# A change to a kernel

A Trainium2 kernel in Tile for eight cores. Each change is traced through the code before it is run; then its result is given, and at the end why.

## The inputs

From the reference program:

~~~python
kernel_name = 'mk_conv_preact_d2_conv_nhwc768_r4_ce2305'
~~~

The reference program's inputs, by name, type and shape, before any split over the cores:

~~~text
x: bfloat16 [64, 14, 14, 192]
L0_conv_qkv_w: bfloat16 [576, 192]
L0_conv_qkv_b: bfloat16 [576]
L0_conv_rel_pos_h: bfloat16 [27, 16]
L0_conv_rel_pos_w: bfloat16 [27, 16]
L0_conv_proj_w: bfloat16 [192, 192]
L0_conv_proj_b: bfloat16 [192]
L1_conv_qkv_w: bfloat16 [192, 576]
L1_conv_qkv_b: bfloat16 [576]
L1_conv_proj_w: bfloat16 [192, 192]
L1_conv_proj_b: bfloat16 [192]
L1_conv_rel_pos_h: bfloat16 [63, 16]
L1_conv_rel_pos_w: bfloat16 [63, 16]
~~~

## The kernel

This version passes the check below.

~~~python
from contextlib import ExitStack
import ml_dtypes
import numpy as np
import concourse.bass as bass
from concourse import mybir
BF = mybir.dt.bfloat16
F32 = mybir.dt.float32
ALU = mybir.AluOpType
ACTF = mybir.ActivationFunctionType
C = 192
T = 196
NIMG = 8
WIN = 76.0
LMIN = 1e-30
GRP = 4
XE = 316
TILE_HEADS = [(0,), (0, 1), (1,), (1, 2), (2,)]
TILE_BLOCK = [0, 1, 3, 4, 6]
TILE_TOK = [0, 128, 60, 188, 120]
def input_shard_spec():
    return {"x": (("core_a", "core_b", "hbm"), None, None, None)}
def const_tables():
    b = np.zeros((128, 128 + 84 + 1024 + 640), np.float32)
    b[:, 0:128] = np.eye(128)
    s78 = b[:, 128:212].reshape(128, 6, 14)
    sel = b[:, 212:1236].reshape(128, 4, 256)
    oh = b[:, 1236:1876]
    for j in range(6):
        for k in range(13):
            s78[13 * j + k, j, k] = 1.0
    for tri in range(4):
        sel[3 * tri + 2, tri, 8:8 + T] = -1.0
    t = np.arange(T)
    for j in range(3):
        for k in range(13):
            oh[48 + 13 * j + k, j * T:(j + 1) * T] = t // 14 == 13 - k
            oh[87 + 13 * j + k, j * T:(j + 1) * T] = t % 14 == 13 - k
    oh[126, 0:T] = -1.0
    oh[127, T:2 * T] = -1.0
    f = np.zeros((128, 96 + 6 + 6 + 7), np.float32)
    p = np.arange(128)
    f[:96, 0:96] = p[:96, None] // 6 == p[None, :96] // 6
    f[:96, 96:102] = p[:96, None] // 16 == np.arange(6)[None]
    f[:, 102:108] = 0.25 * f[:, 96:102]
    for blk, (lo, hi) in enumerate(((0, 128), (0, 68), (68, 128), (0, 128), (0, 8), (8, 128), (0, 76))):
        f[lo:hi, 108 + blk] = 1.0
    return b.astype(ml_dtypes.bfloat16), f
def fview(ap, off, dims):
    return bass.AP(ap.tensor, ap.offset + off, [list(ap.ap[0])] + [list(d) for d in dims])
def kernel(tc, ins, outs):
    nc = tc.nc
    with ExitStack() as st:
        _kernel(tc, nc, st, ins, outs)
def _kernel(tc, nc, st, ins, outs):
    V, S, P, PE, SP = nc.vector, nc.scalar, nc.gpsimd, nc.tensor, nc.sync
    cpool = st.enter_context(tc.sbuf_pool(name="const", bufs=1))
    ptpool = st.enter_context(tc.sbuf_pool(name="pt", bufs=2))
    wpool = st.enter_context(tc.sbuf_pool(name="work", bufs=2))
    ps_s = st.enter_context(tc.psum_pool(name="ps_s", bufs=4))
    ps_o = st.enter_context(tc.psum_pool(name="ps_o", bufs=1))
    ps_m = st.enter_context(tc.psum_pool(name="ps_m", bufs=3))
    def ct(shape, dt, name):
        return cpool.tile(shape, dt, name=name)
    x, out = ins["x"], outs[0]
    tb, tf = const_tables()
    dcb = nc.inline_tensor(tb.view(np.uint8), name="tb").bitcast(BF)
    dcf = nc.inline_tensor(tf.view(np.uint8), name="tf").bitcast(F32)
    cb = ct([128, 1236], BF, "cb")
    cf = ct([128, 115], F32, "cf")
    oh = ct([128, 640], BF, "oh")
    ident = cb[:, 0:128]
    S78 = cb[0:78, 128:212]
    sel = cb[:, 212:1236].rearrange("p (a b) -> p a b", a=4)
    G, m6, m6q, m7 = cf[0:96, 0:96], cf[0:96, 96:102], cf[0:96, 102:108], cf[:, 108:115]
    Kp = [ct([128, 2, 2, GRP, 640], BF, f"Kp{g}") for g in range(2)]
    xall = ct([98, NIMG, 2, C], BF, "xall")
    xin = [xall[:, i] for i in range(NIMG)]
    ylast = ct([98, 2 * C + 2], BF, "ylast")
    V.memset(ylast[:, 2 * C:], 0.0)
    xv = x.rearrange("b h w c -> b (h w) c").rearrange("b (p k) c -> b p k c", k=2)
    w0q = ct([96, 6, C], BF, "w0q")
    w0p = ct([96, 2, C], BF, "w0p")
    wS = [ct([97, 2, 3 * C], BF, f"wS{l}") for l in range(2)]
    wP = [ct([97, 2, C], BF, f"wP{l}") for l in range(2)]
    rp = ct([27, 4, 16], BF, "rp")
    xg = x.rearrange("b h w c -> b (h w) c").rearrange("b (p k) c -> p b (k c)", k=2)
    xa = xall[:].rearrange("p b k c -> p b (k c)")
    S.dma_start(out=cb[:, 0:212], in_=dcb[:, 0:212])
    SP.dma_start(out=xa[:, 0:2], in_=xg[:, 0:2])
    S.dma_start(out=xa[:, 2:GRP], in_=xg[:, 2:GRP])
    SP.dma_start(out=w0q[:], in_=ins["L0_conv_qkv_w"].rearrange("(a p) c -> p a c", p=96))
    S.dma_start(out=cf[:], in_=dcf[:])
    for k, nm in enumerate(("h", "w")):
        for l in range(2):
            (SP, S)[k].dma_start(out=rp[:, 2 * l + k, :], in_=ins[f"L{l}_conv_rel_pos_{nm}"][0:27, :])
    S.dma_start(out=oh[:], in_=dcb[:, 1236:1876])
    SP.dma_start(out=wS[0][96:97, 0, :], in_=ins["L0_conv_qkv_b"][:].unsqueeze(0))
    SP.dma_start(out=cb[:, 212:1236], in_=dcb[:, 212:1236])
    S.dma_start(out=w0p[:], in_=ins["L0_conv_proj_w"].rearrange("(a p) c -> p a c", p=96))
    S.dma_start(out=wP[0][96:97, 0, :], in_=ins["L0_conv_proj_b"][:].unsqueeze(0))
    def late_loads():
        SP.dma_start(out=xa[:, GRP:], in_=xg[:, GRP:])
        SP.dma_start(out=wS[1][0:96], in_=ins["L1_conv_qkv_w"].rearrange("(a p) c -> p a c", p=96))
        SP.dma_start(out=wP[1][0:96], in_=ins["L1_conv_proj_w"].rearrange("(a p) c -> p a c", p=96))
        P.dma_start(out=wS[1][96:97, 0, :], in_=ins["L1_conv_qkv_b"][:].unsqueeze(0))
        P.dma_start(out=wP[1][96:97, 0, :], in_=ins["L1_conv_proj_b"][:].unsqueeze(0))
        SP.dma_start(out=Kp[1][:].rearrange("p a b c d -> p (a b c) d"),
                     in_=oh[:].unsqueeze(1).to_broadcast([128, 16, 640]))
    mhalf = ct([96, 8], F32, "mhalf")
    V.memset(mhalf[:], -0.5)
    ones = ct([128, 98], BF, "ones")
    V.memset(ones[:], 1.0)
    nset = 2
    xh = [[ct([97, 2, XE], BF, f"xh{g}_{i}") for i in range(GRP)] for g in range(nset)]
    Tq = ct([96, 2, GRP, T], BF, "Tq")
    Tk = ct([96, 2, GRP, T], BF, "Tk")
    aTq = ct([96, 2, GRP, T], BF, "aTq")
    relS = ct([78, 2, 2, GRP, T], BF, "relS")
    cB = [ct([96, 2, 6, 14], BF, f"cB{n}") for n in range(GRP)]
    lm = ct([128, 2 * NIMG], F32, "lm")
    Qp = [ct([128, 4, GRP, T], BF, f"Qp{g}") for g in range(nset)]
    Vp = [[ct([128, 7, 4, 17], BF, f"Vp{g}_{i}") for i in range(GRP)] for g in range(nset)]
    OT = [ct([97, 2, T], BF, f"OT{i}") for i in range(2)]
    xT = [[ct([96, 2, T], BF, f"xT{l}_{i}") for i in range(NIMG)] for l in range(2)]
    MT = [ct([128, T], BF, f"MT{i}") for i in range(4)]
    Mb = [ct([128, 2, 128], BF, f"M{i}") for i in range(2)]
    for i in range(GRP):
        P.memset(xh[0][i][96:97, 0, :], 1.0)
    def presets():
        for g in range(nset):
            for i in range(GRP):
                if g:
                    P.memset(xh[g][i][96:97, 0, :], 1.0)
                P.tensor_copy(out=Vp[g][i][:, :, :, 16], in_=m7.unsqueeze(2).to_broadcast([128, 7, 4]))
            P.memset(Mb[g][:], 0.0)
            P.memset(OT[g][96:97, 0, :], 1.0)
    def preset_k():
        for i in range(GRP):
            (S.copy if i < 2 else P.tensor_copy)(out=Kp[0][:, i // 2, i % 2], in_=oh[:].unsqueeze(1).to_broadcast([128, 4, 640]))
    W6 = [[ct([96, 14, 78], BF, f"W6_{l}{k}") for k in range(2)] for l in range(2)]
    def weights0():
        for ci in range(2):
            pw = ps_m.tile([96, 576], BF, name="pw", tag="m")
            for a in range(6):
                PE.transpose(pw[:, a * 96:(a + 1) * 96], w0q[:, a, ci * 96:(ci + 1) * 96], ident[0:96, 0:96])
            V.tensor_copy(out=wS[0][0:96, ci, :], in_=pw[:])
        pw = ps_m.tile([96, 2, C], BF, name="pwp", tag="m")
        for ci in range(2):
            for a in range(2):
                PE.transpose(pw[:, ci, a * 96:(a + 1) * 96], w0p[:, a, ci * 96:(ci + 1) * 96], ident[0:96, 0:96])
        V.tensor_copy(out=wP[0][0:96], in_=pw[:])
    def relweights():
        rep = ct([27, 4, 6, 16], BF, "rep")
        V.tensor_copy(out=rep[:], in_=rp[:].unsqueeze(2).to_broadcast([27, 4, 6, 16]))
        pr = ps_m.tile([96, 4, 28], BF, name="pr", tag="m")
        for k in range(4):
            PE.transpose(pr[:, k, 0:27], rep[:, k].rearrange("p a b -> p (a b)"), ident[0:27, 0:27])
        R = ct([96, 4, 28], F32, "R")
        V.tensor_copy(out=R[:, :, 0:27], in_=pr[:, :, 0:27])
        D = ct([96, 4, 14, 13], F32, "D")
        for k in range(4):
            V.tensor_tensor(out=D[:, k], in0=fview(R[:, k], 0, [[1, 14], [1, 13]]),
                            in1=fview(R[:, k], 13, [[1, 14], [0, 13]]), op=ALU.subtract)
        for l in range(2):
            if l == 1:
                yield
            for k in range(2):
                eng = V if (l == 0 and k == 0) else P
                d = D[:, 2 * l + k]
                for a in range(0, 14, 7):
                    eng.tensor_tensor(
                        out=fview(W6[l][k][:], a * 78, [[78, 7], [13, 6], [1, 13]]),
                        in0=fview(d, a * 13, [[13, 7], [0, 6], [1, 13]]),
                        in1=fview(m6, 0, [[0, 7], [1, 6], [0, 13]]), op=ALU.mult)
    def prep_a(l, i):
        if l == 0:
            pt = ps_m.tile([96, 2, T], BF, name="pxt", tag="m")
            for k in range(2):
                for ci in range(2):
                    PE.transpose(pt[:, ci, k * 98:(k + 1) * 98], xin[i][:, k, ci * 96:(ci + 1) * 96],
                                 ident[0:98, 0:98])
            (S.copy if i in (1, 3) else V.tensor_copy)(out=fview(xT[0][i][:], 0, [[T, 2], [1, 2], [2, 98]]),
                          in_=pt[:].rearrange("p a (k t) -> p a k t", k=2))
    def prep_b(l, stt):
        sv = stt[:].rearrange("p a b s -> p (a b) s")
        me, v0, mo, v1 = (sv[:, :, q] for q in (1, 2, 4, 5))
        w = wpool.tile([96, 8, 8], F32, name="gnw")
        rr = wpool.tile([96, 2, 8], F32, name="gnr")
        V.tensor_add(out=rr[:, 0, :], in0=me, in1=mo)
        V.tensor_add(out=w[:, 0, :], in0=v0, in1=v1)
        V.tensor_mul(out=w[:, 1, :], in0=me, in1=me)
        V.tensor_mul(out=w[:, 2, :], in0=mo, in1=mo)
        V.tensor_add(out=w[:, 1, :], in0=w[:, 1, :], in1=w[:, 2, :])
        V.tensor_scalar(out=w[:, 1, :], in0=w[:, 1, :], scalar1=98.0, scalar2=None, op0=ALU.mult)
        V.tensor_add(out=rr[:, 1, :], in0=w[:, 0, :], in1=w[:, 1, :])
        return rr, w
    def prep_b2(rr, w):
        pg = ps_m.tile([96, 16], F32, name="pg", tag="m")
        PE.matmul(pg[:], G, rr[:].rearrange("p a b -> p (a b)"), start=True, stop=True)
        gs = wpool.tile([96, 2, 8], F32, name="gns")
        V.tensor_copy(out=gs[:].rearrange("p a b -> p (a b)"), in_=pg[:])
        mr = wpool.tile([96, 2, 8], F32, name="gmr")
        V.tensor_scalar(out=mr[:, 0, :], in0=gs[:, 0, :], scalar1=1.0 / 12.0, scalar2=None, op0=ALU.mult)
        V.tensor_scalar(out=w[:, 3, :], in0=gs[:, 1, :], scalar1=1.0 / 1176.0, scalar2=1e-5,
                        op0=ALU.mult, op1=ALU.add)
        V.tensor_mul(out=w[:, 4, :], in0=mr[:, 0, :], in1=mr[:, 0, :])
        V.tensor_sub(out=w[:, 5, :], in0=w[:, 3, :], in1=w[:, 4, :])
        P.tensor_tensor(out=mr[:, 1, :], in0=w[:, 5, :], in1=mhalf[:], op=ALU.pow)
        return mr
    def prep_c(l, g, n, i, mr, eng):
        h = xh[g][n]
        for ci in range(2):
            s = 2 * n + ci
            eng.tensor_scalar(out=h[0:96, ci, 0:T], in0=xT[l][i][:, ci, :], scalar1=mr[:, 0, s:s + 1],
                              scalar2=mr[:, 1, s:s + 1], op0=ALU.subtract, op1=ALU.mult)
        eng.tensor_copy(out=h[0:97, 0, T:XE], in_=h[0:97, 0, 0:XE - T])
        eng.tensor_copy(out=h[0:96, 1, T:XE], in_=h[0:96, 1, 0:XE - T])
    def prep_qk(l, g, n, exact):
        for w in range(2):
            p = ps_m.tile([96, 2, T], F32, name="pqk", tag="m")
            for u in range(2):
                for ci in range(2):
                    kk = 97 if ci == 0 else 96
                    c0 = (2 * w + u) * 96
                    PE.matmul(p[:, u], wS[l][0:kk, ci, c0:c0 + 96], xh[g][n][0:kk, ci, 0:T],
                              start=ci == 0, stop=ci == 1)
            if w == 0:
                S.copy(out=Tq[:, :, n, :], in_=p[:])
            else:
                S.activation(out=Tk[:, :, n, :], in_=p[:], func=ACTF.Copy, scale=0.25)
                if not exact:
                    kc = wpool.tile([96, 2, 14], F32, name="kc")
                    V.tensor_reduce(out=kc[:], in_=fview(p[:], 0, [[T, 2], [1, 14], [14, 14]]),
                                    axis=mybir.AxisListType.X, op=ALU.max, apply_absolute_value=True)
                    P.tensor_tensor(out=cB[n][:], in0=kc[:].unsqueeze(2).to_broadcast([96, 2, 6, 14]),
                                    in1=fview(m6q, 0, [[0, 2], [1, 6], [0, 14]]), op=ALU.mult)
            yield
        if not exact:
            V.tensor_single_scalar(out=aTq[:, :, n, :].bitcast(mybir.dt.uint16), in_=Tq[:, :, n, :].bitcast(mybir.dt.uint16),
                                   scalar=0x7FFF, op=ALU.bitwise_and)
    def prep_rel(l, g):
        for u in range(2):
            for k in range(2):
                for hf in range(2):
                    p = ps_m.tile([78, 7, GRP, 14], F32, name="prl", tag="m")
                    for a in range(7):
                        pos = hf * 7 + a
                        src = Tq[:, u]
                        if k == 0:
                            rhs = fview(src, pos * 14, [[T, GRP], [1, 14]])
                        else:
                            rhs = fview(src, pos, [[T, GRP], [14, 14]])
                        PE.matmul(p[:, a], W6[l][k][:, pos, :], rhs, start=True, stop=True)
                    dst = relS[:, k, u]
                    if k == 0:
                        o = fview(dst, hf * 98, [[14, 7], [T, GRP], [1, 14]])
                    else:
                        o = fview(dst, hf * 7, [[1, 7], [T, GRP], [14, 14]])
                    (S.copy if hf else V.tensor_copy)(out=o, in_=p[:])
                    yield
    def prep_dma(g):
        for v in range(2):
            SP.dma_start(out=Qp[g][0:48, v::2], in_=Tq[48 * v:48 * v + 48])
            for j in range(3):
                r = 48 * v + 16 * j
                (SP if j < 2 else P).dma_start(
                    out=Kp[g][16 * j:16 * j + 16, v, :, :, j * T:(j + 1) * T].rearrange("p a b c -> p (a b) c"),
                    in_=Tk[r:r + 16].rearrange("p a b c -> p (a b) c"))
    def prep_dma_rel(g):
        for k in range(2):
            for v in range(2):
                SP.dma_start(out=Qp[g][48 + 39 * k:87 + 39 * k, v::2], in_=relS[39 * v:39 * v + 39, k])
    mcnt = [0]
    mtof = {}
    def shift_rows(l, g, n, i, M, floor):
        pm = ps_m.tile([128, T], BF, name="pm", tag="m")
        PE.transpose(pm[:, T - 128:T], M[:, 1, :], ident)
        PE.transpose(pm[:, 0:128], M[:, 0, :], ident)
        mt = MT[mcnt[0] % 4]
        mcnt[0] += 1
        if floor:
            V.tensor_scalar(out=mt[:], in0=pm[:], scalar1=0.0, scalar2=None, op0=ALU.max)
        else:
            V.tensor_copy(out=mt[:], in_=pm[:])
        P.dma_start(out=Qp[g][126:127, :, n, :], in_=mt[0:12:3, :])
        P.dma_start(out=Qp[g][127:128, :, n, :], in_=mt[1:12:3, :])
        mtof[(l, i)] = mt
    def boundsteps(l, g, n, i):
        M = Mb[mcnt[0] % 2]
        red = wpool.tile([128, 2, 2, 2, 6], F32, name="red")
        for qc in range(2):
            q0 = 0 if qc == 0 else T - 128
            p = ps_m.tile([128, 2, 2, 6, 14], F32, name="pu", tag="m")
            for u in range(2):
                PE.matmul(p[:, 0, u], aTq[:, u, n, q0:q0 + 128], cB[n][:, u], start=True, stop=False,
                          skip_group_check=True)
                PE.matmul(p[:, 0, u], relS[:, 1, u, n, q0:q0 + 128], S78, start=False, stop=True,
                          skip_group_check=True)
                PE.matmul(p[:, 1, u], relS[:, 0, u, n, q0:q0 + 128], S78, start=True, stop=True,
                          skip_group_check=True)
            V.tensor_reduce(out=red[:, qc], in_=p[:], axis=mybir.AxisListType.X, op=ALU.max)
            yield
        V.scalar_tensor_tensor(out=fview(M[:], 0, [[128, 2], [1, 12]]),
                               in0=red[:, :, 0].rearrange("p a u h -> p a (u h)"), scalar=-WIN,
                               in1=red[:, :, 1].rearrange("p a u h -> p a (u h)"), op0=ALU.add, op1=ALU.add)
        yield
        yield
        yield
        shift_rows(l, g, n, i, M, True)
        yield
    def maxsteps(l, g, n, i):
        M = Mb[mcnt[0] % 2]
        for qc in range(2):
            q0 = 0 if qc == 0 else T - 128
            for pr in range(6):
                s = ps_s.tile([128, 2, T], F32, name="mx", tag="s")
                if pr < 4:
                    PE.matmul(s[:], Qp[g][0:126, pr, n, q0:q0 + 128], Kp[g][0:126, pr % 2, pr // 2, n, 0:2 * T],
                              start=True, stop=True)
                    o = M[:, qc, 3 * pr:3 * pr + 2]
                else:
                    for e in range(2):
                        tri = 2 * (pr - 4) + e
                        PE.matmul(s[:, e, :], Qp[g][0:126, tri, n, q0:q0 + 128],
                                  Kp[g][0:126, tri % 2, tri // 2, n, 2 * T:3 * T], start=True, stop=True)
                    o = fview(M[:, qc], 6 * (pr - 4) + 2, [[3, 2]])
                V.tensor_reduce(out=o, in_=s[:], axis=mybir.AxisListType.X, op=ALU.max)
                yield
        shift_rows(l, g, n, i, M, False)
        yield
    def prep_v(l, g, n):
        p = ps_m.tile([128, 7, 4, 16], F32, name="pv", tag="m")
        for t in range(5):
            hs = TILE_HEADS[t]
            b = TILE_BLOCK[t]
            for ci in range(2):
                kk = 97 if ci == 0 else 96
                w = wS[l][0:kk, ci, :]
                rhs = fview(w, 2 * C + 16 * hs[0], [[16, len(hs)], [48, 4], [1, 16]])
                PE.matmul(p[:, b:b + len(hs)], xh[g][n][0:kk, ci, TILE_TOK[t]:TILE_TOK[t] + 128], rhs,
                          start=ci == 0, stop=ci == 1)
        V.tensor_tensor(out=Vp[g][n][:, :, :, 0:16], in0=p[:],
                        in1=m7.unsqueeze(2).unsqueeze(3).to_broadcast([128, 7, 4, 16]), op=ALU.mult)
    pend = []
    now = [0]
    def at(delay, fn):
        pend.append((now[0] + delay, len(pend), fn))
    def tick():
        now[0] += 1
        while True:
            due = [e for e in pend if e[0] <= now[0]]
            if not due:
                return
            e = min(due, key=lambda e: e[0])
            pend.remove(e)
            e[2]()
    def flush():
        while pend:
            tick()
    def attn(l, g, n, i, each=None, exact=False, done=None):
        mt = mtof[(l, i)]
        PT = ptpool.tile([128, 20, T], BF, name="PT")
        box = {}
        def pv(tri):
            if tri == 0:
                box["o"] = ps_o.tile([128, 2, 4, 51], F32, name="po", tag="o")
            o = box["o"]
            for qc in range(2):
                q0 = 0 if qc == 0 else T - 128
                for tt in range(5):
                    hs = TILE_HEADS[tt]
                    b = TILE_BLOCK[tt]
                    PE.matmul(o[:, qc, tri, hs[0] * 17:(hs[-1] + 1) * 17], PT[:, 5 * tri + tt, q0:q0 + 128],
                              Vp[g][n][:, b:b + len(hs), tri, :], start=tt == 0, stop=tt == 4,
                              skip_group_check=True)
            if tri == 3:
                norm()
                at(4, transp)
        def norm():
            ov = box["o"][:].rearrange("p a b (c d) -> p (a b c) d", d=17)
            rec = wpool.tile([128, 24], F32, name="rec")
            on = wpool.tile([128, 2, C], BF, name="on")
            box["on"] = on
            if exact:
                V.reciprocal(out=rec[:], in_=ov[:, :, 16])
            else:
                k = l * NIMG + i
                lc = wpool.tile([128, 24], F32, name="lc")
                V.tensor_scalar(out=lc[:], in0=ov[:, :, 16], scalar1=LMIN, scalar2=None, op0=ALU.max)
                V.reciprocal(out=rec[:], in_=lc[:])
            V.tensor_tensor(out=on[:].rearrange("p a (c d) -> p (a c) d", d=16), in0=ov[:, :, 0:16],
                            in1=rec[:].unsqueeze(2).to_broadcast([128, 24, 16]), op=ALU.mult)
            if not exact:
                V.tensor_reduce(out=lm[:, k:k + 1], in_=lc[:], axis=mybir.AxisListType.X, op=ALU.min)
                if k == 2 * NIMG - 1:
                    flag()
        def transp():
            on = box["on"]
            pt = ps_m.tile([96, 2, T], BF, name="pot", tag="m")
            for ci in range(2):
                PE.transpose(pt[:, ci, T - 128:T], on[:, 1, ci * 96:(ci + 1) * 96], ident)
                PE.transpose(pt[:, ci, 0:128], on[:, 0, ci * 96:(ci + 1) * 96], ident)
            V.tensor_copy(out=OT[i % 2][0:96], in_=pt[:])
            at(2, proj)
        def proj():
            ot = OT[i % 2]
            if l == 0:
                p = ps_m.tile([96, 2, T], F32, name="pp", tag="m")
                for co in range(2):
                    for ci in range(2):
                        kk = 97 if ci == 0 else 96
                        PE.matmul(p[:, co, :], wP[l][0:kk, ci, co * 96:(co + 1) * 96], ot[0:kk, ci, :],
                                  start=ci == 0, stop=ci == 1)
                V.tensor_tensor(out=xT[1][i][:], in0=p[:], in1=xT[0][i][:], op=ALU.add)
            else:
                p = ps_m.tile([98, 2, C], F32, name="pf", tag="m")
                for k in range(2):
                    for ci in range(2):
                        kk = 97 if ci == 0 else 96
                        PE.matmul(p[:, k, :], ot[0:kk, ci, k::2], wP[l][0:kk, ci, :],
                                  start=ci == 0, stop=False, skip_group_check=True)
                    for ci in range(2):
                        PE.matmul(p[:, k, ci * 96:(ci + 1) * 96], xT[1][i][:, ci, k::2],
                                  ident[0:96, 0:96], start=False, stop=ci == 1, skip_group_check=True)
                if i == NIMG - 1:
                    V.tensor_copy(out=ylast[:, 0:2 * C], in_=p[:].rearrange("p k c -> p (k c)"))
                else:
                    V.tensor_copy(out=xin[i], in_=p[:])
            if done is not None:
                done(i)
        for b in range(10):
            s = ps_s.tile([128, 2, T], F32, name="sc", tag="s")
            for q in range(2):
                t = 2 * b + q
                tri, tt = divmod(t, 5)
                PE.matmul(s[:, q, :], Kp[g][:, tri % 2, tri // 2, n, tt * 128:(tt + 1) * 128], Qp[g][:, tri, n, :],
                          start=True, stop=tt < 3, skip_group_check=True)
                if tt >= 3:
                    PE.matmul(s[:, q, :], sel[:, tri, (tt - 3) * 128:(tt - 2) * 128], mt[:],
                              start=False, stop=True, skip_group_check=True)
            S.activation(out=PT[:, 2 * b:2 * b + 2, :], in_=s[:], func=ACTF.Exp)
            if b in (2, 4, 7, 9):
                at(3, lambda tri=(2, 4, 7, 9).index(b): pv(tri))
            tick()
            if each is not None:
                each(b)
    def prep(l, g, grp, exact=False):
        lead = l == 0 and g == 0 and not exact
        stt = wpool.tile([96, GRP, 2, 6], F32, name="stt")
        for n, i in enumerate(grp):
            if l == 1 and n == GRP - 1:
                for _ in range(7):
                    yield
            if l == 0 and not exact:
                prep_a(l, i)
            for ci in range(2):
                V.bn_stats(out=stt[:, n, ci, :], in_=xT[l][i][:, ci, :])
            yield
        rr, w = prep_b(l, stt)
        for _ in range(0 if lead else 3):
            yield
        mr = prep_b2(rr, w)
        for _ in range(1 if lead else 4):
            yield
        for n, i in enumerate(grp):
            prep_c(l, g, n, i, mr, V)
            if n % 2:
                yield
        for n, i in enumerate(grp):
            for _ in prep_qk(l, g, n, exact):
                pass
            if lead:
                warm(1)
            yield
        prep_dma(g)
        for q, _ in enumerate(prep_rel(l, g)):
            if lead:
                warm(1)
            if q % 2:
                yield
        prep_dma_rel(g)
        if exact:
            for n, i in enumerate(grp):
                prep_v(l, g, n)
            return
        bs = [boundsteps(l, g, n, grp[n]) for n in range(2)]
        for f in bs:
            next(f)
            next(f)
            if lead:
                prep_v(l, g, bs.index(f))
            yield
        if not lead:
            for n in range(GRP):
                prep_v(l, g, n)
                if n % 2:
                    yield
        for f in bs:
            drain(f)
            yield
        if lead:
            for n in range(2, GRP):
                prep_v(l, g, n)
    def drain(gen):
        if gen is not None:
            for _ in gen:
                pass
    A, B = list(range(GRP)), list(range(GRP, NIMG))
    every = ct([98, NIMG - 1, 8, 2 * C], BF, "every")
    elast = ct([98, 8, 2 * C + 2], BF, "elast")
    ov = out.rearrange("b h w c -> b (h w) c").rearrange("(r b) (p k) c -> b p r (k c)", r=8, k=2)
    ALL8 = [list(range(8))]
    def send(cc, i):
        if i < NIMG - 1:
            cc.remote_dma_broadcast_einops(every[:, i], xin[i].rearrange("p k c -> p (k c)"),
                                           remote_sem=cc.sems[i], repeat="R p f -> S p R f")
        else:
            cc.remote_dma_broadcast_einops(elast[:], ylast[:], remote_sem=cc.sems[i], repeat="R p f -> S p R f")
    def store(cc, i):
        if i < NIMG - 1:
            cc.wait_inc(cc.sems[i], 16, acquire=[every[:, i]])
            SP.dma_start(out=ov[i], in_=every[:, i])
        else:
            cc.wait_inc(cc.sems[i], 16, acquire=[elast[:]])
            SP.dma_start(out=ov[i], in_=elast[:, :, 0:2 * C])
    def stage(l, g, grp, side, cc=None):
        def done(i):
            if cc is not None:
                send(cc, i)
                if i > 0:
                    store(cc, i - 1)
        for n, i in enumerate(grp):
            nxt = boundsteps(l, g, n + 2, grp[n + 2]) if n + 2 < GRP else None
            def each(b):
                if side is not None:
                    next(side, None)
                if nxt is not None:
                    next(nxt, None)
            attn(l, g, n, i, each, done=done)
            drain(nxt)
        drain(side)
    def flag():
        f = wpool.tile([128, 2], F32, name="f")
        V.tensor_reduce(out=f[:, 0:1], in_=lm[:], axis=mybir.AxisListType.X, op=ALU.min)
        fb = wpool.tile([128, 1], BF, name="fb")
        V.tensor_scalar(out=fb[:], in0=f[:, 0:1], scalar1=LMIN, scalar2=None, op0=ALU.is_le)
        pf = ps_m.tile([98, 1], F32, name="pfl", tag="m")
        PE.matmul(pf[:], ones[:], fb[:], start=True, stop=True)
        V.tensor_copy(out=ylast[:, 2 * C:2 * C + 1], in_=pf[:])
    wz = ct([128, 2, T], BF, "wz")
    V.memset(wz[:], 0.0)
    def warm(n):
        for _ in range(n):
            s = ps_s.tile([128, 2, T], F32, name="wm", tag="s")
            PE.matmul(s[:], wz[:, 0, 0:128], wz[:], start=True, stop=True)
    order = tc.manual_schedule(engines={mybir.EngineType.PE})
    order.__enter__()
    pre = prep(0, 0, A)
    warm(8)
    for _ in range(4):
        next(pre)
    warm(14)
    next(pre)
    rw = relweights()
    weights0()
    next(rw)
    presets()
    preset_k()
    warm(10)
    drain(pre)
    late_loads()
    drain(rw)
    stage(0, 0, A, prep(0, 1, B))
    stage(0, 1, B, prep(1, 0, A))
    with tc.collective(replica_groups=ALL8, shared_outs=[every[:], elast[:]], sems=NIMG) as cc:
        stage(1, 0, A, prep(1, 1, B), cc)
        stage(1, 1, B, None, cc)
        flush()
        order.__exit__(None, None, None)
        store(cc, NIMG - 1)
    fs = ct([1, 1], F32, "fs")
    V.tensor_reduce(out=fs[:], in_=elast[0:1, :, 2 * C], axis=mybir.AxisListType.X, op=ALU.add)
    fi = ct([1, 1], mybir.dt.int32, "fi")
    V.tensor_copy(out=fi[:], in_=fs[:])
    redo = nc.values_load(fi[0:1, 0:1], min_val=0, max_val=1024)
    with tc.If(redo > 0):
        for l in range(2):
            for g, grp in enumerate((A, B)):
                drain(prep(l, g, grp, True))
                for n, i in enumerate(grp):
                    drain(maxsteps(l, g, n, i))
                    attn(l, g, n, i, None, True)
                    flush()
        with tc.collective(replica_groups=ALL8, shared_outs=[every[:], elast[:]], sems=NIMG) as cc:
            for i in range(NIMG):
                send(cc, i)
            for i in range(NIMG):
                store(cc, i)
~~~

## The check

Each version is built for the chip and then run in the instruction-level simulator with its race detector on. The run must end, and the outputs must be finite and agree with the reference within bounds. A version can fail by a data race, a semaphore race, a deadlock, NaN or inf, wrong values, a read of memory that it has not written, or a refusal by the build. The simulator fills memory that was never written with NaN and refuses most reads of bytes that still belong to an earlier tile. Tile gives a tile its slot at its first write; tiles of one tag take their slots in the order in which the code first writes them, while other ready work may be reordered; a deadlock over slots is found when the kernel is built.

## Change 1, to the kernel above

~~~diff
--- before.py
+++ after.py
@@ -20,28 +20,26 @@
 def input_shard_spec():
     return {"x": (("core_a", "core_b", "hbm"), None, None, None)}
 def const_tables():
-    b = np.zeros((128, 128 + 84 + 1024 + 640), np.float32)
+    b = np.zeros((128, 128 + 84 + 640), np.float32)
     b[:, 0:128] = np.eye(128)
     s78 = b[:, 128:212].reshape(128, 6, 14)
-    sel = b[:, 212:1236].reshape(128, 4, 256)
-    oh = b[:, 1236:1876]
+    oh = b[:, 212:852]
     for j in range(6):
         for k in range(13):
-            s78[13 * j + k, j, k] = 1.0
-    for tri in range(4):
-        sel[3 * tri + 2, tri, 8:8 + T] = -1.0
+            s78[13 * j + k, j, k] = 1.0 + 2.0 ** -7
     t = np.arange(T)
     for j in range(3):
         for k in range(13):
             oh[48 + 13 * j + k, j * T:(j + 1) * T] = t // 14 == 13 - k
             oh[87 + 13 * j + k, j * T:(j + 1) * T] = t % 14 == 13 - k
     oh[126, 0:T] = -1.0
+    oh[126, 2 * T:3 * T] = -1.0
     oh[127, T:2 * T] = -1.0
     f = np.zeros((128, 96 + 6 + 6 + 7), np.float32)
     p = np.arange(128)
     f[:96, 0:96] = p[:96, None] // 6 == p[None, :96] // 6
     f[:96, 96:102] = p[:96, None] // 16 == np.arange(6)[None]
-    f[:, 102:108] = 0.25 * f[:, 96:102]
+    f[:, 102:108] = 0.25 * (1.0 + 2.0 ** -7) * f[:, 96:102]
     for blk, (lo, hi) in enumerate(((0, 128), (0, 68), (68, 128), (0, 128), (0, 8), (8, 128), (0, 76))):
         f[lo:hi, 108 + blk] = 1.0
     return b.astype(ml_dtypes.bfloat16), f
@@ -65,12 +63,11 @@
     tb, tf = const_tables()
     dcb = nc.inline_tensor(tb.view(np.uint8), name="tb").bitcast(BF)
     dcf = nc.inline_tensor(tf.view(np.uint8), name="tf").bitcast(F32)
-    cb = ct([128, 1236], BF, "cb")
+    cb = ct([128, 212], BF, "cb")
     cf = ct([128, 115], F32, "cf")
     oh = ct([128, 640], BF, "oh")
     ident = cb[:, 0:128]
     S78 = cb[0:78, 128:212]
-    sel = cb[:, 212:1236].rearrange("p (a b) -> p a b", a=4)
     G, m6, m6q, m7 = cf[0:96, 0:96], cf[0:96, 96:102], cf[0:96, 102:108], cf[:, 108:115]
     Kp = [ct([128, 2, 2, GRP, 640], BF, f"Kp{g}") for g in range(2)]
     xall = ct([98, NIMG, 2, C], BF, "xall")
@@ -78,8 +75,9 @@
     ylast = ct([98, 2 * C + 2], BF, "ylast")
     V.memset(ylast[:, 2 * C:], 0.0)
     xv = x.rearrange("b h w c -> b (h w) c").rearrange("b (p k) c -> b p k c", k=2)
-    w0q = ct([96, 6, C], BF, "w0q")
-    w0p = ct([96, 2, C], BF, "w0p")
+    scratch = Kp[1][0:96, 0, 0].rearrange("p a b -> p (a b)")
+    w0q = scratch[:, 0:6 * C].rearrange("p (a b) -> p a b", a=6)
+    w0p = scratch[:, 6 * C:8 * C].rearrange("p (a b) -> p a b", a=2)
     wS = [ct([97, 2, 3 * C], BF, f"wS{l}") for l in range(2)]
     wP = [ct([97, 2, C], BF, f"wP{l}") for l in range(2)]
     rp = ct([27, 4, 16], BF, "rp")
@@ -88,15 +86,14 @@
     S.dma_start(out=cb[:, 0:212], in_=dcb[:, 0:212])
     SP.dma_start(out=xa[:, 0:2], in_=xg[:, 0:2])
     S.dma_start(out=xa[:, 2:GRP], in_=xg[:, 2:GRP])
-    SP.dma_start(out=w0q[:], in_=ins["L0_conv_qkv_w"].rearrange("(a p) c -> p a c", p=96))
+    SP.dma_start(out=w0q, in_=ins["L0_conv_qkv_w"].rearrange("(a p) c -> p a c", p=96))
     S.dma_start(out=cf[:], in_=dcf[:])
     for k, nm in enumerate(("h", "w")):
         for l in range(2):
             (SP, S)[k].dma_start(out=rp[:, 2 * l + k, :], in_=ins[f"L{l}_conv_rel_pos_{nm}"][0:27, :])
-    S.dma_start(out=oh[:], in_=dcb[:, 1236:1876])
+    S.dma_start(out=oh[:], in_=dcb[:, 212:852])
     SP.dma_start(out=wS[0][96:97, 0, :], in_=ins["L0_conv_qkv_b"][:].unsqueeze(0))
-    SP.dma_start(out=cb[:, 212:1236], in_=dcb[:, 212:1236])
-    S.dma_start(out=w0p[:], in_=ins["L0_conv_proj_w"].rearrange("(a p) c -> p a c", p=96))
+    S.dma_start(out=w0p, in_=ins["L0_conv_proj_w"].rearrange("(a p) c -> p a c", p=96))
     S.dma_start(out=wP[0][96:97, 0, :], in_=ins["L0_conv_proj_b"][:].unsqueeze(0))
     def late_loads():
         SP.dma_start(out=xa[:, GRP:], in_=xg[:, GRP:])
@@ -119,10 +116,11 @@
     cB = [ct([96, 2, 6, 14], BF, f"cB{n}") for n in range(GRP)]
     lm = ct([128, 2 * NIMG], F32, "lm")
     Qp = [ct([128, 4, GRP, T], BF, f"Qp{g}") for g in range(nset)]
+    Qc = [ct([128, 4, GRP, T], BF, f"Qc{g}") for g in range(nset)]
     Vp = [[ct([128, 7, 4, 17], BF, f"Vp{g}_{i}") for i in range(GRP)] for g in range(nset)]
     OT = [ct([97, 2, T], BF, f"OT{i}") for i in range(2)]
     xT = [[ct([96, 2, T], BF, f"xT{l}_{i}") for i in range(NIMG)] for l in range(2)]
-    MT = [ct([128, T], BF, f"MT{i}") for i in range(4)]
+    MT = [ct([12, T], BF, f"MT{i}") for i in range(4)]
     Mb = [ct([128, 2, 128], BF, f"M{i}") for i in range(2)]
     for i in range(GRP):
         P.memset(xh[0][i][96:97, 0, :], 1.0)
@@ -157,7 +155,7 @@
             PE.transpose(pr[:, k, 0:27], rep[:, k].rearrange("p a b -> p (a b)"), ident[0:27, 0:27])
         R = ct([96, 4, 28], F32, "R")
         V.tensor_copy(out=R[:, :, 0:27], in_=pr[:, :, 0:27])
-        D = ct([96, 4, 14, 13], F32, "D")
+        D = ct([96, 4, 14, 13], BF, "D")
         for k in range(4):
             V.tensor_tensor(out=D[:, k], in0=fview(R[:, k], 0, [[1, 14], [1, 13]]),
                             in1=fview(R[:, k], 13, [[1, 14], [0, 13]]), op=ALU.subtract)
@@ -261,6 +259,7 @@
     def prep_dma(g):
         for v in range(2):
             SP.dma_start(out=Qp[g][0:48, v::2], in_=Tq[48 * v:48 * v + 48])
+            SP.dma_start(out=Qc[g][0:48, v::2], in_=Tq[48 * v:48 * v + 48])
             for j in range(3):
                 r = 48 * v + 16 * j
                 (SP if j < 2 else P).dma_start(
@@ -270,8 +269,8 @@
         for k in range(2):
             for v in range(2):
                 SP.dma_start(out=Qp[g][48 + 39 * k:87 + 39 * k, v::2], in_=relS[39 * v:39 * v + 39, k])
+                SP.dma_start(out=Qc[g][48 + 39 * k:87 + 39 * k, v::2], in_=relS[39 * v:39 * v + 39, k])
     mcnt = [0]
-    mtof = {}
     def shift_rows(l, g, n, i, M, floor):
         pm = ps_m.tile([128, T], BF, name="pm", tag="m")
         PE.transpose(pm[:, T - 128:T], M[:, 1, :], ident)
@@ -279,12 +278,13 @@
         mt = MT[mcnt[0] % 4]
         mcnt[0] += 1
         if floor:
-            V.tensor_scalar(out=mt[:], in0=pm[:], scalar1=0.0, scalar2=None, op0=ALU.max)
+            V.tensor_scalar(out=mt[:], in0=pm[0:12], scalar1=0.0, scalar2=None, op0=ALU.max)
         else:
-            V.tensor_copy(out=mt[:], in_=pm[:])
+            V.tensor_copy(out=mt[:], in_=pm[0:12])
         P.dma_start(out=Qp[g][126:127, :, n, :], in_=mt[0:12:3, :])
         P.dma_start(out=Qp[g][127:128, :, n, :], in_=mt[1:12:3, :])
-        mtof[(l, i)] = mt
+        P.dma_start(out=Qc[g][127:128, :, n, :], in_=mt[1:12:3, :])
+        P.dma_start(out=Qc[g][126:127, :, n, :], in_=mt[2:12:3, :])
     def boundsteps(l, g, n, i):
         M = Mb[mcnt[0] % 2]
         red = wpool.tile([128, 2, 2, 2, 6], F32, name="red")
@@ -358,7 +358,6 @@
         while pend:
             tick()
     def attn(l, g, n, i, each=None, exact=False, done=None):
-        mt = mtof[(l, i)]
         PT = ptpool.tile([128, 20, T], BF, name="PT")
         box = {}
         def pv(tri):
@@ -433,11 +432,8 @@
             for q in range(2):
                 t = 2 * b + q
                 tri, tt = divmod(t, 5)
-                PE.matmul(s[:, q, :], Kp[g][:, tri % 2, tri // 2, n, tt * 128:(tt + 1) * 128], Qp[g][:, tri, n, :],
-                          start=True, stop=tt < 3, skip_group_check=True)
-                if tt >= 3:
-                    PE.matmul(s[:, q, :], sel[:, tri, (tt - 3) * 128:(tt - 2) * 128], mt[:],
-                              start=False, stop=True, skip_group_check=True)
+                PE.matmul(s[:, q, :], Kp[g][:, tri % 2, tri // 2, n, tt * 128:(tt + 1) * 128],
+                          (Qc if tt >= 3 else Qp)[g][:, tri, n, :], start=True, stop=True)
             S.activation(out=PT[:, 2 * b:2 * b + 2, :], in_=s[:], func=ACTF.Exp)
             if b in (2, 4, 7, 9):
                 at(3, lambda tri=(2, 4, 7, 9).index(b): pv(tri))
@@ -457,10 +453,10 @@
                 V.bn_stats(out=stt[:, n, ci, :], in_=xT[l][i][:, ci, :])
             yield
         rr, w = prep_b(l, stt)
-        for _ in range(0 if lead else 3):
+        for _ in range(0 if lead else 4):
             yield
         mr = prep_b2(rr, w)
-        for _ in range(1 if lead else 4):
+        for _ in range(1 if lead else 5):
             yield
         for n, i in enumerate(grp):
             prep_c(l, g, n, i, mr, V)
@@ -485,6 +481,7 @@
             return
         bs = [boundsteps(l, g, n, grp[n]) for n in range(2)]
         for f in bs:
+            next(f)
             next(f)
             next(f)
             if lead:
@@ -547,12 +544,12 @@
         pf = ps_m.tile([98, 1], F32, name="pfl", tag="m")
         PE.matmul(pf[:], ones[:], fb[:], start=True, stop=True)
         V.tensor_copy(out=ylast[:, 2 * C:2 * C + 1], in_=pf[:])
-    wz = ct([128, 2, T], BF, "wz")
+    wz = ct([128, 128], BF, "wz")
     V.memset(wz[:], 0.0)
     def warm(n):
         for _ in range(n):
             s = ps_s.tile([128, 2, T], F32, name="wm", tag="s")
-            PE.matmul(s[:], wz[:, 0, 0:128], wz[:], start=True, stop=True)
+            PE.matmul(s[:].rearrange("p a b -> p (a b)")[:, 0:384], wz[:], wz[:].unsqueeze(1).to_broadcast([128, 3, 128]), start=True, stop=True)
     order = tc.manual_schedule(engines={mybir.EngineType.PE})
     order.__enter__()
     pre = prep(0, 0, A)
~~~

### Trace

1. The hunks, in order:
   - `const_tables`: `sel` removed, `oh` moved to columns 212:852, row 126 gains -1 over 2T:3T, and `S78` and `m6q` are scaled by 1+2^-7.
   - `cb` shrinks to [128, 212].
   - `w0q` and `w0p` become views of `Kp[1]`.
   - The `sel` load is dropped.
   - `Qc` is added, two tiles of [128, 4, 4, 196]. `MT` shrinks to [12, T].
   - `D` becomes bf16.
   - `prep_dma` and `prep_dma_rel` also fill `Qc`.
   - `shift_rows` reads `pm[0:12]` and issues two more row DMAs. `mtof` is gone.
   - The score loop uses one matmul per tile.
   - `prep` yields twice more, and gives each bound generator a third `next(f)`.
   - `wz` shrinks to [128, 128], with a broadcast moving operand.

2. Table and score algebra. Does each key column still get its own head's shift?
   - Keys 0..195 are head 0, 196..391 head 1, 392..587 head 2 and 588..639 padding.
   - Tiles 0 to 2 cover 0..383 and use `Qp`: row 126 (`mt` rows 0, 3, 6, 9) against -1 on head 0, row 127 (rows 1, 4, 7, 10) against -1 on head 1. The new -1 on head 2 is outside these tiles.
   - Tile 3 starts at 384, so it has eight head 1 keys and then head 2. `Qc` row 127 carries rows 1, 4, 7, 10 and row 126 carries rows 2, 5, 8, 11.
   - Tile 4 is head 2 and zero padding, masked by `m7`.
   - The old `sel` offset 8 is 392-384. The algebra agrees.

3. Who writes `Qc` before `attn` reads all 128 rows? `Qc[g][0:48, v::2]` for v=0,1 gives rows 0..47. `Qc[g][48 + 39 * k:87 + 39 * k, v::2]` gives 48..86 and 87..125. `shift_rows` gives 126 and 127 for each n. `maxsteps` reads only `Qp` rows 0:126, and the exact path fills `Qc` through the same helpers. Every byte has a writer traced earlier.

4. Weight scratch. `Kp[1][0:96, 0, 0]` flattens to 4*640 = 2560 elements, and the views end at 8*192 = 1536. `weights0()` reads them by PE transposes and is traced before `late_loads()`, which overwrites all of `Kp[1]`. The framework tracks that write after read, so the DMA waits for the transposes.

5. `MT` with 12 partitions: `pm[0:12]` holds the twelve columns of M, and `mt[2:12:3, :]` is rows 2, 5, 8, 11, four as needed. The removed `mt` matmul was the only reader of rows 12 and up.

6. Score bank. `s` is 2*196*4 = 1568 B, one bank. q=0 opens and closes its group, then q=1 opens. The Trainium skill's page on PSUM says `first_mm` clears bits and not data, so q=0 keeps its values. `warm` writes 384 columns from a moving operand of 3*128 = 384, and nobody reads that tile. Matmuls with equal counts and different ranks occur already (`S78` [78, 84] into [128, 6, 14]).

7. `D` in bf16: W6 was bf16(D times 0 or 1), so the rounding only moves earlier. 1+2^-7 is exact in bf16.

8. The third `next(f)`. `M = Mb[mcnt[0] % 2]` runs at each generator's first `next`, and `mcnt` grows only in `shift_rows`.
   - With mcnt=c, f0 takes Mb[c%2] and its third `next` runs the `scalar_tensor_tensor` into M.
   - f1 starts with mcnt still c, takes the same Mb, and its third `next` overwrites M. Before the change both writes came inside the drains, each followed by its own transposes.
   - Now both drains transpose image 1's bounds, so image 0 of the group gets image 1's shift.
   - Does that alter the output? The shift is one number per query and head, and cancels in the normalisation unless exp leaves its range. M is floored at 0 after subtracting 76, so bounds below 76 give zero shift for both images. A sum at or below 1e-30 sends the kernel to the exact path, and overflow needs a score more than about 12 above the other image's bound. The inputs' size is not printed, so this stays possible only.

9. Timing of `prep` in a stage with l=0: 4+4+5+2+4+4 = 23 yields precede the bounds, so they begin at the 24th `each`, after the two `nxt` generators (20 steps) are drained. `red`, with two slots, is not shared three ways. The total of 29 stays below 40, and the l=1 case adds 7. No slot cycle appears.

10. Space, bytes per partition, since `Qc` adds 12544:
    - cb 424, cf 460, oh 1280, Kp 40960, xall 6144, ylast 772, wS 4608, wP 1536, rp 128, mhalf 32, ones 196: 56540.
    - xh 10112, Tq/Tk/aTq 9408, relS 6272, cB 1344, lm 64: 83740.
    - Qp 12544, Qc 12544, Vp 7616, OT 1568, xT 12544, MT 1568, Mb 1024: 133148.
    - W6 8736, rep 768, R 448, D 1456: 144556.
    - every 43008, elast 6176, wz 256: 193996.
    - PT 2*7840 = 15680; work pool 2*(192+256+64+64+64+112+192+96+768+96+8+2) = 3828: 213504. `fs` and `fi` add 8.

11. Against the limit. The Trainium skill's page on SBUF gives 224 KiB active less 16 KiB of descriptor scratch, 212992 B. The sum, 213512, is 520 over, before padding to 32 B (16 B on each of 16 `xT` and 8 `xh` tiles, 24 on each `MT` and `W6`), which brings it near 214400. The old sum is 213504-12544+2048+3072+1456+528 = 208064, which fits with its padding, so the count is consistent with the passing code. The `const` tiles all have their own names in a pool of one slot each, PT and the work tiles are counted at two slots a name, and all three SBUF pools stay open to the end, so nothing more is shared.

12. Weighing. The dataflow of `Qc`, the riskiest new access, closes by step 3. The shared `Mb` is a real slip, visible only for large scores. The space sum passes the stated size on every schedule and is met first, at build time. The skill's size is given as approximate and the excess is small, so doubt remains. The forecast is a refusal for lack of SBUF space.

Verdict before the run: the build refuses it (chance of passing: 42 in 100).

### Result

The version was refused by the build.

~~~text
ValueError: Not enough space for pool "work" with 3.875 kb per partition, max_allocated=0 in MemoryType.SB. There was 2.1875 kb per partition left
Pool allocated at kernel.py:71
~~~

## Trying a fix

Steps 10 and 11 found it: the `work` pool needs 3.875 kb, 3968 B, and 2.1875 kb, 2240 B, remain, so 1728 B must go. `D` and `rep` are dead before `Qc[1]` is first filled. Step 8's shared `Mb` is mended too.

~~~diff
--- before.py
+++ after.py
@@ -149,6 +149,7 @@
         V.tensor_copy(out=wP[0][0:96], in_=pw[:])
     def relweights():
-        rep = ct([27, 4, 6, 16], BF, "rep")
-        V.tensor_copy(out=rep[:], in_=rp[:].unsqueeze(2).to_broadcast([27, 4, 6, 16]))
+        early = Qc[1][0:96].rearrange("p a b c -> p (a b c)")
+        rep = early[0:27, 768:1152].rearrange("p (a b c) -> p a b c", a=4, b=6)
+        V.tensor_copy(out=rep, in_=rp[:].unsqueeze(2).to_broadcast([27, 4, 6, 16]))
         pr = ps_m.tile([96, 4, 28], BF, name="pr", tag="m")
         for k in range(4):
@@ -156,5 +157,5 @@
         R = ct([96, 4, 28], F32, "R")
         V.tensor_copy(out=R[:, :, 0:27], in_=pr[:, :, 0:27])
-        D = ct([96, 4, 14, 13], BF, "D")
+        D = early[:, 0:728].rearrange("p (a b c) -> p a b c", a=4, b=14)
         for k in range(4):
             V.tensor_tensor(out=D[:, k], in0=fview(R[:, k], 0, [[1, 14], [1, 13]]),
@@ -287,5 +288,5 @@
         P.dma_start(out=Qc[g][126:127, :, n, :], in_=mt[2:12:3, :])
     def boundsteps(l, g, n, i):
-        M = Mb[mcnt[0] % 2]
+        M = Mb[n % 2]
         red = wpool.tile([128, 2, 2, 2, 6], F32, name="red")
         for qc in range(2):
~~~

Padded to 32 B, `D` frees 1472 B and `rep` 768 B, so 4480 B remain for 3968 B. `drain(rw)` is traced before `prep(0, 1, B)` fills `Qc[1]`, and the fills wait for the last reads of `D`. With `n % 2`, paired bound generators use different `Mb` tiles, and images 2 and 3 finish before the next pair starts. The risks are the 512 B margin and a timing or value fault that the refusal hid; both look moderate. Chance of passing: 82 in 100.

The patched version passed the check.

The run confirms that the space freed suffices for the build and that the check passes; the patched version was not run on a chip. For the check, the patch cures the fault and keeps the change. The first fills of `Qc[1]` must now wait for the last reads of `D` and `rep`, so that freedom is given up. `Qp[1]` could hold both as well. No run tested `M = Mb[n % 2]` alone, so it is not proven.

## Why change 1 failed

The rule is the builder's, read from the message: each pool must fit in what the pools before it leave per partition. The Trainium skill's SBUF page agrees on the size (about 208 KiB usable).

The kernel before the change had no `Qc`, which adds 12544 B. The other hunks return 7104 B unpadded, so the change grows the total by 5440 B, padded or not. The message's shortfall is 1728 B, so the earlier version had only 3712 B free.

On a chip. The build refuses this version, so no program exists and nothing reaches a chip.

The trace in hindsight. Steps 10 and 11 decided it, by the real cause; the sum of 213512 B recounts right. Step 11 is false at "brings it near 214400": the padding that it lists, 576 B, brings 213512 B only to 214088 B, and padding every tile, `fs` and `fi` included, gives 194912 + 15680 + 3968 = 214560 B. From 212992 B, the message's shortfall implies 214720 B, 160 B above the recount and unexplained. The doubt over the approximate limit is settled: it binds. Step 8's shared `Mb` recounts true from `mcnt`, but no run shows what it does to the outputs: the failing version was never built, and the patched version no longer has it.

To carry over. When a change adds SBUF tiles, as it does with `Qc`, total the bytes per partition of every SBUF pool open at the same time, each tile padded to 32 B and counted once per slot, against the usable size, counting what the same change frees.
